# A change to a kernel

A Trainium2 kernel in raw Bass. Each change is traced through the code before it is run; then its result is given, and at the end why.

## The inputs

From the reference program:

~~~python
kernel_name = 'mk_xattn_ffn_d1_seqx_r4_e6dd6f'
~~~

The reference program's inputs, by name, type and shape:

~~~text
x: float32 [32, 128, 512]
ctx_2048: float32 [32, 128, 512]
mask_Bx1xSxS_fk0: float32 [32, 1, 128, 128]
L0_xattn_Wq: float32 [512, 512]
L0_xattn_Wk: float32 [512, 512]
L0_xattn_Wv: float32 [512, 512]
L0_xattn_Wo: float32 [512, 512]
L0_xattn_gate: float32 [1, 32, 1, 1]
L0_ffn_router_w: float32 [8, 512]
L0_ffn_w1: float32 [8, 704, 512]
L0_ffn_w2: float32 [8, 512, 352]
~~~

## The kernel

This version passes the check below. Parts that the changes do not touch are left out, as marked.

~~~python
from contextlib import ExitStack
import numpy as np
import concourse.bass as bass
from concourse import mybir
F32, F32R, F16 = mybir.dt.float32, mybir.dt.float32r, mybir.dt.float16
BF16, I32, U32 = mybir.dt.bfloat16, mybir.dt.int32, mybir.dt.uint32
ALU, ACT, AX = mybir.AluOpType, mybir.ActivationFunctionType, mybir.AxisListType
P = 128
NB = 32
T = NB * P
D = 512
NC_ = D // P
NH = 32
# ... lines 14 to 28 left out
OCTETS = NH // 8
RING = 5
HALVES = ((0, 0), (1, 1), (1, 0), (0, 1))
class Batch:
    def __init__(self, it, off, unroll=2):
        self.it, self.off, self.unroll = it, off, unroll
        self.n = unroll * it + off
        self.par = off % 2
# ... lines 37 to 41 left out
    def __init__(self, sem, per=1):
        self.sem, self.per = sem, per
    def at(self, batch, k=None):
        value = self.per * batch.n + (self.per if k is None else k)
        return max(value, 0) if isinstance(value, int) else value
class ListRows:
    def __init__(self, sem):
        self.sem = sem
    def at(self, batch):
        return 32 * batch.n + 16 * NE
# ... lines 52 to 56 left out
    def at(self, batch):
        value = 16 * batch.use(len(self.sems)) + 16
        return max(value, 0) if isinstance(value, int) else value
def attention_phase(nc, ctx, dram, keep):
# ... lines 61 to 64 left out
    def ev(name, per=1):
        return Event(keep["semaphores"].enter_context(nc.semaphore(name)), per)
# ... lines 67 to 71 left out
    iot, slot, tiles, ends, ex, begin, valid, at, exi, ati = keep["slots"]
    wts = keep["qkv"] + [sb("w_o", [P, NC_, 2, D], F16)]
    wq, wk, wv, wo = wts
    identr = sb("identr", [P, P], F32R)
# ... lines 76 to 81 left out
    xin = sb("xin", [P, 2, D], F32)
    xres = sb("xres", [P, 2, D], F32)
    cin = sb("cin", [P, D], F32)
    msk = sb("msk", [P, 2, P], F32)
    mskp = sb("mskp", [P, 2, 2, P], F32R)
    stat = sb("stat", [P, 2, 8], F32)
    mv = sb("mv", [P, 2, 4], F32)
    mhalf = sb("mhalf", [P, 1], F32)
    xcs = sb("xcs", [P, 2, D], F16)
    xT = sb("xT", [P, 2, NC_, P], F16)
    cT = sb("cT", [P, 2, NC_, P], F16)
    t1 = sb("t1", [P, D], F32)
    t2 = sb("t2", [P, D], F32)
    t3 = sb("t3", [P, D], F32)
    identf = t3[:, 0:P]
    qs = sb("qs", [P, NH, 4, HD], F16)
    ks = sb("ks", [P, NH, 4, HD], F16)
    aks = sb("aks", [P, NH, 4, HD], F16)
    qkk = sb("qkk", [P, RING, 3, 4, P], F16)
    vv = sb("vv", [P, 2, 2, NH, VW], F32)
    mx = sb("mx", [P, 4, PAIRS], F32)
    mr = sb("mr", [P, 4, PAIRS], F32)
    mp = sb("mp", [P, 2, P], BF16)
    mT = sb("mT", [P, 2, P], BF16)
    pr = sb("pr", [P, 2, 4, P], F32)
    avT = sb("avT", [P, 4, P], F32)
    rc = sb("rc", [P, 2, 8], F32)
    part2 = sb("part2", [P, 2, 8, HD], F32)
    on = sb("on", [P, D], F32)
    nat = sb("nat", [P, D], F32)
    oT = sb("oT", [P, 2, NC_, P], F16)
    x2 = sb("x2", [P, D], F32)
    ohs = sb("ohs", [P, 2, D], F16)
    hT = sb("hT", [P, 2, NC_, P], F16)
    rwf = sb("rwf", [P, NC_, NE], F32)
    rw = sb("rw", [P, NC_, 2, NE], F16)
    lg = sb("lg", [P, NE], F32)
    top = sb("top", [P, 8], F32)
    key = sb("key", [P, 2, NE], F32)
    lowest = sb("lowest", [P, 2], F32)
    gap = sb("gap", [P, 4], F32)
    w2nd = sb("w2nd", [P, 1], F32)
    iota8 = sb("iota8", [P, NE], F32)
    ebase = sb("ebase", [P, NE], F32)
    oh = sb("oh", [P, 2, NE], F32)
    sel = sb("sel", [P, NE], BF16)
    unsel = sb("unsel", [P, NE], F32)
    wsel = sb("wsel", [P, NE], F32)
    tok = sb("tok", [P, 2], F32)
    chosen = sb("chosen", [P, 2, NE], F32)
    place = sb("place", [P, 2], F32)
    pos = sb("pos", [P, NE], F32)
    posi = sb("posi", [P, NE], I32)
    row = sb("row", [P, NE, 2], F32)
    st = [ps(f"st{k}", [P, 4, P], F32) for k in range(2)]
    av = [ps(f"av{k}", [P, 4, P], F32) for k in range(2)]
    ma = [ps(f"ma{k}", [P, 512], F32) for k in range(2)]
    md = [ps(f"md{k}", [P, 512], F32) for k in range(2)]
    sm = [bank[:, :].rearrange("p (a n) -> p a n", a=4) for bank in md]
    def half(bank):
        return bank[:, :].bitcast(F16).rearrange("p (a n) -> p a n", a=8)
    x_in, c_in, m_in, w_in = ld("x_in", 2), ld("c_in", 1), ld("m_in", 2), ld("w_in", 1)
    xr_in = ld("xr_in", 2)
    out_st, h2_st = ld("out_st", 1), ld("h2_st", 1)
    list_st, list_held, list_pad = ListRows(ev("list_st").sem), ev("list_held"), ld("list_pad", 1)
    pad_on, pad_c = ev("pad_on"), ev("pad_c")
    const_in, wt_in = ld("const_in", 1), [ld(f"wt_in{k}", 1) for k in range(4)]
    pool_c, dve_c, act_c = ev("pool_c"), ev("dve_c"), ev("act_c")
    iot_d = ev("iot_d")
    wt_hi, wt_lo = ev("wt_hi"), ev("wt_lo")
    x_part = ev("x_part", 2)
    x_ve, x_rs, x_n = (ev(n) for n in ("x_ve", "x_rs", "x_n"))
    x_hi, x_lo, x_tp, x_T = ev("x_hi"), ev("x_lo"), ev("x_tp"), ev("x_T")
    c_hi, c_lo = ev("c_hi"), ev("c_lo")
    ak_p, av_p, q_p, k_p, v_p = (ev(n) for n in ("ak_p", "av_p", "q_p", "k_p", "v_p"))
    ak_hi, ak_lo, av_v, v_v = ev("ak_hi"), ev("ak_lo"), ev("av_v"), ev("v_v")
    q_t1, q_t2, q_r, q_hi, q_lo = (ev(n) for n in ("q_t1", "q_t2", "q_r", "q_hi", "q_lo"))
    k_t1, k_t2, k_r, k_hi, k_lo = (ev(n) for n in ("k_t1", "k_t2", "k_r", "k_hi", "k_lo"))
    m_hi, m_lo = ev("m_hi"), ev("m_lo")
    w_hi, w_lo = ev("w_hi"), ev("w_lo")
    stk_t, stk_o = ev("stk_t", GROUPS), ev("stk_o", GROUPS)
    s_mask = ev("s_mask", GROUPS)
    s_pe = [ev("s_pe_even", GROUPS), ev("s_pe_odd", GROUPS)]
    s_max = [ev("s_max_even", GROUPS), ev("s_max_odd", GROUPS)]
    m_part, mp3, mp_t, m_T = ev("m_part", 4), ev("mp3"), ev("mp_t"), ev("m_T")
    t_pe, p_ex, av_pe, n_o = ev("t_pe", 2 * GROUPS), ev("p_ex", 2 * GROUPS), ev("av_pe", 2 * GROUPS), ev("n_o", 4)
    v_T, v_back = ev("v_T", 4), ev("v_back", 4)
    n_rc, n_rg, n_o2 = (ev(n, 4) for n in ("n_rc", "n_rg", "n_o2"))
    tg_r = sb("tg_r", [P, OCTETS, 2, 4], F32)
    o_hi, o_lo, o_tp, o_T, o_p, x_2 = (ev(n) for n in ("o_hi", "o_lo", "o_tp", "o_T", "o_p", "x_2"))
    h_part = ev("h_part", 2)
    h_ve, h_rs, h_n, h_hi, h_lo = (ev(n) for n in ("h_ve", "h_rs", "h_n", "h_hi", "h_lo"))
    h_tp, h_T, r_p, r_lg = (ev(n) for n in ("h_tp", "h_T", "r_p", "r_lg"))
    r_pick = ev("r_pick", 10)
    r_gap, r_ex, r_weigh = ev("r_gap"), ev("r_ex"), ev("r_weigh", 3)
    r_sel, r_wsel, r_row = (ev(n) for n in ("r_sel", "r_wsel", "r_row"))
    f_p, f_c, f_pos, f_cnt, f_step = ev("f_p"), ev("f_c"), ev("f_pos"), ev("f_cnt"), ev("f_step", 4)
    block = ctx.enter_context(nc.Block())
    A0 = Batch(0, 0)
    def whole(n):
        return isinstance(n.n, int) and n.n == 0
    def walk(eng, step, first, last):
        def near(b, lacks):
            step(b, *(None if d in lacks else b.shift(d) for d in (-2, -1, 1, 2)))
        first(Batch(0, 0))
        for n in range(NB):
            b = Batch(0, n)
            near(b, [d for d in (-2, -1, 1, 2) if not 0 <= n + d < NB])
        last(Batch(0, NB - 1))
    def place_of(n, o):
        k = OCTETS * n.n + o
        return k % RING, Batch(0, (k - RING) // OCTETS), (k - RING) % OCTETS
    def heads(t):
        return t[:, :].rearrange("p (h d) -> p h d", d=HD)
    def twice(t):
        return heads(t).unsqueeze(2).to_broadcast([P, NH, 2, HD])
    def slice_of(n, part):
        return w1s[:, bass.ds(n.n, 1), part, :].rearrange("p a n -> p (a n)")
    def m_bank():
        return md[0][:, :].bitcast(BF16)[:, 0:2 * P].rearrange(
            "p (a n) -> p a n", a=2)
    @block.sync
    def _(sp):
        def load_x(n):
            source = dram["x"](n)
            sp.wait_ge(x_n.sem, x_n.at(n.shift(-2)))
            sp.dma_start(xin[:, n.par, :], source).then_inc(x_in.sem(n), 16)
        def load_residual(n):
            source = dram["x"](n)
            sp.wait_ge(x_2.sem, x_2.at(n.shift(-2)))
            sp.dma_start(xres[:, n.par, :], source).then_inc(xr_in.sem(n), 16)
        def load_c(n):
            source = dram["ctx"](n)
            sp.wait_ge(c_lo.sem, c_lo.at(n.shift(-1)))
            sp.dma_start(cin[:, :], source).then_inc(c_in.sem(n), 16)
        def load_m(n):
            source = dram["mask"](n)
            sp.wait_ge(m_lo.sem, m_lo.at(n.shift(-2)))
            for bank_read in s_max:
                sp.wait_ge(bank_read.sem, bank_read.at(n.shift(-2)))
            sp.dma_start(msk[:, n.par, :], source).then_inc(m_in.sem(n), 16)
        def load_w(n):
            source = dram["w1"](n)
            sp.wait_ge(w_lo.sem, w_lo.at(n.shift(-1)))
            sp.dma_start(wst[:, :], source).then_inc(w_in.sem(n), 16)
        def store(n):
            out, h2 = dram["out"](n), dram["h2"](n)
            sp.wait_ge(x_2.sem, x_2.at(n))
            sp.dma_start(out, x2[:, :]).then_inc(out_st.sem(n), 16)
            sp.wait_ge(h_lo.sem, h_lo.at(n))
            sp.wait_ge(h_hi.sem, h_hi.at(n))
            sp.dma_start(h2, ohs[:, :, :].rearrange("p a n -> p (a n)")).then_inc(h2_st.sem(n), 16)
        for k, n in enumerate((0, 1, 2, 3)):
            stage = keep["stage"](n)
            sp.dma_start(stage, dram["w"][n]).then_inc(wt_in[n].sems[0], 16)
            if k == 0:
                load_c(A0)
                load_x(A0)
                load_m(A0)
                sp.dma_start(rope[:, :, :], dram["rope"]).then_inc(const_in.sems[0], 16)
                sp.dma_start(tg[:, :], dram["gate"].to_broadcast([P, NH])).then_inc(const_in.sems[0], 16)
                sp.dma_start(rwf[:, :, :], dram["router"]).then_inc(const_in.sems[0], 16)
        load_w(A0)
        sp.wait_ge(pad_on.sem, 1)
        sp.dma_start(dram["lists"].rearrange("(k q) n -> k (q n)", k=P), on[:, :]).then_inc(list_pad.sem(A0), 16)
        load_x(A0.shift(1))
# ... lines 248 to 269 left out
    def _(pool):
# ... lines 271 to 341 left out
        def paths_added(n, o):
            gate = tg_r[:, o, :, :].rearrange("p r j -> p (r j)").unsqueeze(2).to_broadcast([P, 8, HD])
# ... lines 344 to 391 left out
    def _(act):
# ... lines 393 to 401 left out
        act.activation(tg_r[:, :, :, :], tg[:, :].rearrange("p (o j r) -> p o r j", o=OCTETS, r=2),
# ... lines 403 to 419 left out
        def adapter_values(n):
            act.wait_ge(av_p.sem, av_p.at(n))
            act.wait_ge(av_pe.sem, av_pe.at(n.shift(-2)))
            act.activation(vv[:, n.par, 1, :, 0:HD], heads(ma[1]), ACT.Copy, scale=1 / WS).then_inc(av_v.sem, 1)
        def mask_hi(n):
            act.wait_ge(m_in.sem(n), m_in.at(n))
            act.wait_ge(t_pe.sem, t_pe.at(n.shift(-2)))
            act.activation(mskp[:, n.par, 0, :], msk[:, n.par, :], ACT.Copy).then_inc(m_hi.sem, 1)
# ... lines 428 to 435 left out
        def own_values(n):
            act.wait_ge(v_p.sem, v_p.at(n))
            act.wait_ge(av_pe.sem, av_pe.at(n.shift(-2)))
            act.activation(vv[:, n.par, 0, :, 0:HD], heads(ma[0]), ACT.Copy, scale=1 / WS).then_inc(v_v.sem, 1)
# ... lines 440 to 446 left out
        def exps(n, u):
# ... lines 448 to 450 left out
            act.activation(pr[:, r, :, :], st[r][:, :, :], ACT.Exp).then_inc(p_ex.sem, 1)
# ... lines 452 to 566 left out
    def _(dve):
# ... lines 568 to 571 left out
        def mask_lo(n):
            dve.wait_ge(m_hi.sem, m_hi.at(n))
            dve.tensor_tensor(mskp[:, n.par, 1, :], msk[:, n.par, :], mskp[:, n.par, 0, :].bitcast(F32),
                              ALU.subtract).then_inc(m_lo.sem, 1)
# ... lines 576 to 578 left out
        def stats_x(n):
            dve.wait_ge(x_in.sem(n), x_in.at(n))
            dve.bn_stats(stat[:, 0, 0:6], xin[:, n.par, :]).then_inc(x_part.sem, 1)
# ... lines 582 to 586 left out
        def norm_x(n):
# ... lines 588 to 590 left out
            dve.tensor_scalar(nat[:, :], xin[:, n.par, :], mv[:, 0, 0:1], mv[:, 0, 3:4], ALU.subtract,
# ... lines 592 to 594 left out
        for bank in av:
            dve.memset(bank[:, :, :], 0.0)
        dve.tensor_copy(ident16[:, :], identf).then_inc(dve_c.sem, 1)
        dve.tensor_copy(identr[:, :], identf).then_inc(dve_c.sem, 1)
# ... lines 599 to 619 left out
        def rotate(n, tab, bank, t, proj, e1, e2, free):
            dve.wait_ge(proj.sem, proj.at(n))
            free()
            cos = rope[:, tab, :].unsqueeze(1).to_broadcast([P, NH, HD])
            dve.tensor_tensor(heads(t), heads(bank), cos, ALU.mult).then_inc(e1.sem, 1)
            for j in range(2):
                a, z = slice(8 * j, 8 * j + 8), slice(8 - 8 * j, 16 - 8 * j)
                sin = rope[:, tab + 1, a].unsqueeze(1).to_broadcast([P, NH, HD // 2])
# ... lines 628 to 641 left out
        def maxima(n, t):
            for k in range(2 * (t % 2), 2 * (t % 2) + 2):
                (path, r), o = HALVES[k], t // 2
                dve.wait_ge(s_pe[r].sem, s_pe[r].at(n, 2 * o + k // 2 + 1))
                if path == 0:
                    dve.tensor_tensor(sm[r][:, :, :], sm[r][:, :, :],
                                      msk[:, n.par, :].unsqueeze(1).to_broadcast([P, 4, P]),
                                      ALU.add).then_inc(s_mask.sem, 1)
                    dve.wait_ge(s_mask.sem, s_mask.at(n, 2 * o + r + 1))
                dve.tensor_reduce(mx[:, 2 * path + r, 4 * o:4 * o + 4], sm[r][:, :, :], AX.X,
                                  ALU.max).then_inc(s_max[r].sem, 1)
        def neg_max(n, b=None):
# ... lines 654 to 656 left out
            rows = mp[:, :, :].rearrange("q a (r k p) -> q (a r) k p", r=2, k=4)
            p3 = [rows[:, :, k, :] for k in range(3)]
# ... lines 659 to 672 left out
        def normal(n, o):
# ... lines 674 to 679 left out
            dve.tensor_tensor(part2[:, :, :, :], bank[:, :, :, 0:HD],
                              rc[:, :, :].unsqueeze(3).to_broadcast([P, 2, 8, HD]), ALU.mult).then_inc(n_o2.sem, 1)
# ... lines 682 to 684 left out
        def residual(n):
# ... lines 686 to 688 left out
            dve.scalar_tensor_tensor(out=x2[:, :], in0=md[1][:, :], scalar=1 / WS, in1=xres[:, n.par, :],
# ... lines 690 to 738 left out
        def router_weights(n):
            dve.wait_ge(r_ex.sem, r_ex.at(n))
            dve.tensor_scalar(gap[:, 2:3], gap[:, 1:2], 1.0, None, ALU.add).then_inc(r_weigh.sem, 1)
            if whole(n):
# ... lines 743 to 747 left out
                dve.tensor_copy(row[:, :, :].bitcast(I32)[:, :, 0], tok[:, 0:1].to_broadcast([P, NE]))
# ... lines 749 to 752 left out
            else:
                dve.wait_ge(list_st.sem, list_st.at(n.shift(-1)))
                dve.tensor_copy(row[:, 0:2, :].bitcast(I32)[:, :, 0],
                                tok[:, 0:1].to_broadcast([P, 2])).then_inc(r_weigh.sem, 1)
# ... lines 757 to 760 left out
        def router_rows(n):
# ... lines 762 to 770 left out
            else:
                dve.tensor_tensor(pos[:, :], pos[:, :], ebase[:, :], ALU.add).then_inc(f_step.sem, 1)
                dve.wait_ge(f_step.sem, f_step.at(n, 1))
                dve.tensor_tensor(chosen[:, :, :], oh[:, :, :], pos[:, :].unsqueeze(1).to_broadcast([P, 2, NE]),
# ... lines 775 to 851 left out
        def experts_slots():
# ... lines 853 to 864 left out
            table(dve.tensor_copy(steps[:, 1:NE, :], steps[:, 0:1, :].to_broadcast([P, NE - 1, T // P])))
            table(dve.tensor_tensor(steps[:, :, :], count[:, :].unsqueeze(2).to_broadcast([P, NE, T // P]),
# ... lines 867 to 869 left out
            table(dve.tensor_tensor(past[:, :, :], ends[:, :].unsqueeze(1).to_broadcast([P, SLOTS, NE]),
                                    slot[:, :].unsqueeze(2).to_broadcast([P, SLOTS, NE]), ALU.is_le))
            table(dve.tensor_tensor(past2[:, :, :], past[:, :, :],
                                    tiles[:, :].unsqueeze(1).to_broadcast([P, SLOTS, NE]), ALU.mult))
            table(dve.tensor_reduce(ex[:, :], past[:, :, :], AX.X, ALU.add))
            table(dve.tensor_reduce(begin[:, :], past2[:, :, :], AX.X, ALU.add))
            table(dve.tensor_scalar(valid[:, :], ex[:, :], float(NE), None, ALU.is_lt))
            table(dve.tensor_tensor(ex[:, :], ex[:, :], valid[:, :], ALU.mult))
            table(dve.tensor_tensor(at[:, :], slot[:, :], begin[:, :], ALU.subtract))
            table(dve.scalar_tensor_tensor(out=at[:, :], in0=ex[:, :], scalar=float(T // P), in1=at[:, :],
                                           op0=ALU.mult, op1=ALU.add))
            table(dve.tensor_copy(exi[:, :], ex[:, :]))
            table(dve.tensor_tensor(ati[:, :], at[:, :], valid[:, :], ALU.mult))
            assert made[0] == TAB
        walk(dve, step, first, last)
    @block.tensor
    def _(pe):
        def transposes(bank, src):
            for part in range(2):
                for c in range(NC_):
                    i = pe.transpose(half(bank)[:, part * NC_ + c, :], src[:, part, c * P:(c + 1) * P], ident16[:, :])
            return i
        def project(bank, xt, w, cols=D):
            for n in range(len(TERMS) * NC_):
                (a, z), c = TERMS[n // NC_], n % NC_
                i = pe.matmul(bank[:, 0:cols], xt[:, a, c, :], w[:, c, z, :], start=(n == 0), stop=(n == 11))
            return i
        def wait_weight(k):
            pe.wait_ge(wt_lo.sem, k)
        def x_turn(n):
            pe.wait_ge(x_hi.sem, x_hi.at(n))
            pe.wait_ge(x_lo.sem, x_lo.at(n))
            pe.wait_ge(v_v.sem, v_v.at(n.shift(-1)))
            transposes(ma[0], xcs).then_inc(x_tp.sem, 1)
        def q(n):
            pe.wait_ge(x_T.sem, x_T.at(n))
            project(ma[0], xT, wq).then_inc(q_p.sem, 1)
        def k(n):
            pe.wait_ge(av_v.sem, av_v.at(n.shift(-1)))
            project(ma[1], xT, wk).then_inc(k_p.sem, 1)
        def ak(n):
            pe.wait_ge(c_hi.sem, c_hi.at(n))
            pe.wait_ge(c_lo.sem, c_lo.at(n))
            pe.wait_ge(k_t1.sem, k_t1.at(n))
            pe.wait_ge(k_t2.sem, k_t2.at(n))
            project(ma[1], cT, wk).then_inc(ak_p.sem, 1)
        def v(n):
            pe.wait_ge(stk_o.sem, stk_o.at(n, GROUPS - 1))
            project(ma[0], xT, wv).then_inc(v_p.sem, 1)
        def avp(n):
            pe.wait_ge(stk_o.sem, stk_o.at(n))
            project(ma[1], cT, wv).then_inc(av_p.sem, 1)
        def turn_pairs(src, bank, at, p0, count):
            for p in range(count):
                pair = src[:, 2 * (p0 + p):2 * (p0 + p) + 2, :, :].rearrange("q h a d -> q (h a d)")
                i = pe.transpose(half(bank)[:, at + p, :], pair, ident16[:, :])
            return i
        def stack(n, g):
            if g == 0:
                pe.wait_ge(q_lo.sem, q_lo.at(n))
                pe.wait_ge(k_lo.sem, k_lo.at(n))
                pe.wait_ge(ak_lo.sem, ak_lo.at(n))
                pe.wait_ge(f_cnt.sem, f_cnt.at(n.shift(-3)))
            if g >= 2:
                pe.wait_ge(stk_o.sem, stk_o.at(n, g - 1))
            turn_pairs(qs, ma[g % 2], 0, 2 * g, 2)
            turn_pairs(ks, ma[g % 2], 2, 2 * g, 2)
            turn_pairs(aks, ma[g % 2], 4, 2 * g, 2).then_inc(stk_t.sem, 1)
        def half_scores(n, o, k):
            path, r = HALVES[k]
            slot, rows = place_of(n, o)[0], slice(64 * r, 64 * r + 64)
            pe.wait_ge(stk_o.sem, stk_o.at(n, 2 * o + 2))
            pe.wait_ge(s_max[r].sem, s_max[r].at(n, 2 * o + k // 2))
            if o == 0 and k < 2:
                pe.wait_ge(r_lg.sem, r_lg.at(n.shift(-2)))
            for j in range(4):
                i = pe.matmul(sm[r][:, j, :], qkk[rows, slot, 0, j, :], qkk[rows, slot, 1 + path, j, :],
                              start=True, stop=True)
            i.then_inc(s_pe[r].sem, 1)
        def scores(n, t):
            for k in range(2):
                half_scores(n, t // 2, 2 * (t % 2) + k)
        def max_turn(n):
            pe.wait_ge(mp3.sem, mp3.at(n))
            for path in range(2):
                i = pe.transpose(m_bank()[:, path, :], mp[:, path, :], ident_bf[:, :])
            i.then_inc(mp_t.sem, 1)
        def scores_T(n, w):
            o, path = w // 2, w % 2
            slot = place_of(n, o)[0]
            if w == 0:
                pe.wait_ge(m_T.sem, m_T.at(n))
                pe.wait_ge(m_lo.sem, m_lo.at(n))
                pe.wait_ge(m_hi.sem, m_hi.at(n))
# ... lines 964 to 974 stand in the diff
                    pe.matmul(st[r][:, j, :], qkk[rows, slot, 1 + path, j, :], qkk[rows, slot, 0, j, :],
                              start=(path == 1 and j == 0), stop=False, skip_group_check=True)
            for j in range(4):
                for r in range(2):
                    rows, p = slice(64 * r, 64 * r + 64), 4 * o + j
                    i = pe.matmul(st[r][:, j, :], hsel[rows, p:p + 1].to_broadcast([64, P]), mT[rows, path, :],
                                  start=False, stop=(j == 3), skip_group_check=True)
                    if j == 3:
                        i.then_inc(t_pe.sem, 1)
        def values(n, u):
            o, path, r = u // 4, u // 2 % 2, u % 2
            pe.wait_ge(p_ex.sem, p_ex.at(n, u + 1))
            if u == 0:
                pe.wait_ge(av_v.sem, av_v.at(n))
                pe.wait_ge(v_v.sem, v_v.at(n))
            if u % 4 == 0:
                pe.wait_ge(n_o2.sem, n_o2.at(n, u // 4 - 1))
            for j in range(4):
                i = pe.matmul(av[o % 2][VC * j:VC * j + VW, 2 * path + r, :], vv[:, n.par, path, 8 * o + 2 * j + r, :],
                              pr[:, r, j, :], start=True, stop=True)
            i.then_inc(av_pe.sem, 1)
        def values_back(n, o):
            pe.wait_ge(v_T.sem, v_T.at(n, o + 1))
            for k in range(4):
                i = pe.transpose(av[o % 2][:, k, :], avT[:, k, :], identr[:, :].bitcast(F32))
            i.then_inc(v_back.sem, 1)
        def out_turn(n):
            pe.wait_ge(o_hi.sem, o_hi.at(n))
            pe.wait_ge(o_lo.sem, o_lo.at(n))
            transposes(md[0], ohs).then_inc(o_tp.sem, 1)
        def out_project(n):
            pe.wait_ge(o_T.sem, o_T.at(n))
            project(md[1], oT, wo).then_inc(o_p.sem, 1)
        def h_turn(n):
            pe.wait_ge(h_lo.sem, h_lo.at(n))
            pe.wait_ge(h_hi.sem, h_hi.at(n))
            transposes(md[0], ohs).then_inc(h_tp.sem, 1)
        def router(n):
            pe.wait_ge(h_T.sem, h_T.at(n))
            project(md[1], hT, rw, NE).then_inc(r_p.sem, 1)
        def places(n, query_batch=None):
            pe.wait_ge(r_sel.sem, r_sel.at(n))
            pe.wait_ge(f_cnt.sem, f_cnt.at(n.shift(-1)))
            if query_batch:
                pe.wait_ge(q_t1.sem, q_t1.at(query_batch))
                pe.wait_ge(q_t2.sem, q_t2.at(query_batch))
            pe.matmul(ma[0][:, 0:NE], tri[:, :], sel[:, :], start=True, stop=True)
            pe.matmul(ma[0][:, NE:2 * NE], ones[:, :], sel[:, :], start=True, stop=True).then_inc(f_p.sem, 1)
        def step(b, c, d, n, m):
            if n:
                k(n)
            scores_T(b, 0)
            if d:
                out_turn(d)
            if n:
                ak(n)
            values(b, 0)
            values(b, 1)
            scores_T(b, 1)
            if d:
                out_project(d)
            if c:
                places(c, n)
            values(b, 2)
            values(b, 3)
            scores_T(b, 2)
            if n:
                stack(n, 0)
            values(b, 4)
            if n:
                stack(n, 1)
            values(b, 5)
            scores_T(b, 3)
            values_back(b, 0)
            if n:
                stack(n, 2)
            values(b, 6)
            if d:
                h_turn(d)
            if n:
                stack(n, 3)
            values(b, 7)
            if d:
                router(d)
            scores_T(b, 4)
            if n:
                scores(n, 0)
            values(b, 8)
            if n:
                scores(n, 1)
                stack(n, 4)
            values(b, 9)
            scores_T(b, 5)
            if n:
                scores(n, 2)
                stack(n, 5)
            values(b, 10)
            values_back(b, 1)
            if n:
                scores(n, 3)
            values(b, 11)
            scores_T(b, 6)
            if n:
                stack(n, 6)
                scores(n, 4)
            values(b, 12)
            if n:
                stack(n, 7)
                scores(n, 5)
            values(b, 13)
            scores_T(b, 7)
            values_back(b, 2)
            if n:
                v(n)
                scores(n, 6)
            values(b, 14)
            if m:
                x_turn(m)
            values(b, 15)
            if n:
                avp(n)
                scores(n, 7)
            values_back(b, 3)
            if m:
                q(m)
            if n:
                max_turn(n)
        def first(n):
            pe.wait_ge(dve_c.sem, 1)
            x_turn(n)
            wait_weight(1)
            q(n)
            wait_weight(2)
            k(n)
            ak(n)
            for g in range(4):
                stack(n, g)
            for t in range(GROUPS):
                if t in (2, 3, 4, 5):
                    stack(n, t + 2)
                scores(n, t)
            wait_weight(4)
            pe.wait_ge(dve_c.sem, 4)
            v(n)
            x_turn(n.shift(1))
            avp(n)
            q(n.shift(1))
            max_turn(n)
        def last(n):
            out_turn(n)
            out_project(n)
            places(n.shift(-1))
            h_turn(n)
            router(n)
            places(n)
        walk(pe, step, first, last)
def expert_phase(nc, ctx, dram, keep):
    def sb(name, shape, dt):
        return ctx.enter_context(nc.sbuf_tensor(name, shape, dt))
    def ps(name, shape, dt):
        return ctx.enter_context(nc.psum_tensor(name, shape, dt))
    def sem(name):
        return keep["semaphores"].enter_context(nc.semaphore(name))
    def ev(name, per=1):
        return Event(sem(name), per)
    w1s, count, ident16, held = keep["w1s"], keep["count"], keep["ident16"], keep["held"]
    tab = keep["tab"]
    iot, slot, tiles, ends, ex, begin, valid, at, exi, ati = keep["slots"]
    KF = len(FCH)
    w2f = keep["w2f"] + [sb("w2f3", [P, KF, D], F32)]
    w2s = sb("w2s", [P, NE, KF, 2, D], F16)
    lrow = sb("lrow", [P, LB, 2], F32)
    wrow = sb("wrow", [P, 2], F32)
    hg = sb("hg", [P, 2, 2, D], F16)
    hgT = sb("hgT", [P, 2, 2, NC_, P], F16)
    sg = sb("sg", [P, F], F32)
    ya = sb("ya", [P, F], F32)
    yp = sb("yp", [P, 2, F], F16)
    yT = sb("yT", [P, 2, KF, P], F16)
    yo = [sb(f"yo{k}", [P, D], F32) for k in range(LB)]
    dst = sb("dst", [P, LB], I32)
    y1 = [[ps(f"y1_{k}{j}", [P, 512], F32) for j in range(2)] for k in range(2)]
    px = ps("px", [P, 8, P], F16)
    py = ps("py", [P, 8, P], F16)
    y2 = [ps(f"y2_{k}", [P, 512], F32) for k in range(2)]
    w2_in = keep["w2_in"]
    w2_hi, w2_lo = ev("w2_hi"), ev("w2_lo")
# ... lines 1162 to 1164 left out
    gather_held = ev("gather_held")
    add_held = ev("add_held")
    w_row, g_tp, g_T, gate_p, up_p, g_silu, y_a, y_hi, y_lo, y_tp, y_T, y_p, y_o = (
        ev(n) for n in ("w_row", "g_tp", "g_T", "gate_p", "up_p", "g_silu", "y_a", "y_hi", "y_lo", "y_tp",
# ... lines 1169 to 1202 left out
    def _(pool):
        def gather(s):
# ... lines 1205 to 1208 left out
            pool.indirect_dma_start(
                out=hg[:, s.par, :, :].rearrange("p a n -> p (a n)"), out_offset=None, in_=dram["h2_rows"],
# ... lines 1211 to 1233 left out
    def _(act):
        def rows_turned(s):
            act.wait_ge(g_tp.sem, g_tp.at(s))
            act.wait_ge(up_p.sem, up_p.at(s.shift(-2)))
            act.activation(hgT[:, s.par, :, :, :].rearrange("p a c n -> p (a c) n"), px[:, :, :],
# ... lines 1239 to 1245 left out
        def step(s, is_first, is_last):
            act.wait_ge(gate_p.sem, gate_p.at(s))
            act.wait_ge(y_a.sem, y_a.at(s.shift(-1)))
            act.activation(sg[:, :], y1[s.par][0][:, 0:F], ACT.Silu, scale=1 / WS).then_inc(g_silu.sem, 1)
# ... lines 1250 to 1258 left out
        def expert_out(s):
# ... lines 1260 to 1262 left out
            act.activation(yo[s.off % LB][:, :], y2[s.par][:, :], ACT.Copy, scale=wrow[:, s.par:s.par + 1]
# ... lines 1264 to 1266 left out
    def _(dve):
# ... lines 1268 to 1273 left out
        def step(s, is_first, is_last):
# ... lines 1275 to 1278 left out
            dve.scalar_tensor_tensor(out=wrow[:, s.par:s.par + 1], in0=lrow[:, s.off % LB, 1:2],
# ... lines 1280 to 1285 left out
            dve.scalar_tensor_tensor(out=ya[:, :], in0=y1[s.par][1][:, 0:F], scalar=YS / WS, in1=sg[:, :],
# ... lines 1287 to 1291 left out
            for part in range(2):
                dve.tensor_copy(yT[:, part, 0:2, :], py[:, KF * part:KF * part + 2, :])
                i = dve.tensor_copy(yT[0:96, part, 2, :], py[0:96, KF * part + 2, :])
# ... lines 1295 to 1297 left out
    def _(pe):
        def turn_rows(s):
            pe.wait_ge(g_in.sem(s), g_in.at(s))
            pe.wait_ge(g_T.sem, g_T.at(s.shift(-1)))
            for part in range(2):
                for c in range(NC_):
                    i = pe.transpose(px[:, part * NC_ + c, :], hg[:, s.par, part, c * P:(c + 1) * P], ident16[:, :])
            i.then_inc(g_tp.sem, 1)
        def inner(s, j, e):
# ... lines 1307 to 1309 left out
            for a, z in TERMS:
                for c in range(NC_):
                    w = w1s[:, bass.ds(e * NC_ + c, 1), z, j * F:(j + 1) * F].rearrange("p a n -> p (a n)")
                    i = pe.matmul(y1[s.par][j][:, 0:F], hgT[:, s.par, a, c, :], w, start=(n == 0), stop=(n == 11))
                    n += 1
            i.then_inc((gate_p, up_p)[j].sem, 1)
        def turn_inner(s):
            pe.wait_ge(y_hi.sem, y_hi.at(s))
            pe.wait_ge(y_lo.sem, y_lo.at(s))
            for part in range(2):
                for k, (f0, fn) in enumerate(FCH):
                    i = pe.transpose(py[0:fn, KF * part + k, :], yp[:, part, f0:f0 + fn], ident16[:, :])
            i.then_inc(y_tp.sem, 1)
        def outer(s, e):
# ... lines 1324 to 1326 left out
            for a, z in TERMS:
                for k, (f0, fn) in enumerate(FCH):
                    w = w2s[0:fn, bass.ds(e, 1), k, z, :].rearrange("p a n -> p (a n)")
                    i = pe.matmul(y2[s.par][:, :], yT[0:fn, a, k, :], w, start=(n == 0), stop=(n == 8))
# ... lines 1331 to 1422 left out
~~~

## The check

Each version is built for the chip and then run in the instruction-level simulator with its race detector on. The run must end, and the outputs must be finite and agree with the reference within bounds. A version can fail by a data race, a semaphore race, a deadlock, NaN or inf, wrong values, a read of memory that it has not written, or a refusal by the build. The simulator fills memory that was never written with NaN and refuses most reads of bytes that still belong to an earlier tile.

## Change 1, to the kernel above

~~~diff
--- before.py
+++ after.py
@@ -964,11 +964,13 @@
             else:
                 pe.wait_ge(p_ex.sem, p_ex.at(n, 2 * w))
             if path == 0:
-                for r in range(2):
+                for swap in range(2):
                     for part in range(2):
-                        pe.matmul(st[r][:, :, :], mskp[:, n.par, part, :],
-                                  identr[:, :].unsqueeze(1).to_broadcast([P, 4, P]), start=(part == 0), stop=False,
-                                  skip_group_check=True)
+                        for r in range(2):
+                            rows = slice(64 * (r ^ swap), 64 * (r ^ swap) + 64)
+                            pe.matmul(st[r][:, :, rows], mskp[rows, n.par, part, :],
+                                      identr[rows, rows].unsqueeze(1).to_broadcast([64, 4, 64]), start=(part == 0),
+                                      stop=False, skip_group_check=True)
             for j in range(4):
                 for r in range(2):
                     rows = slice(64 * r, 64 * r + 64)
~~~

### Trace

1. The diff has one hunk, in `scores_T`, under `if path == 0`.
   - The loop order becomes `swap`, `part`, `r`.
   - Each matmul contracts 64 rows of `mskp` and `identr` instead of 128, and writes a 64-column slice in each of the four j blocks of `st[r]`.
   - `start=(part == 0)` and `stop=False` stay, now issued eight times rather than four.
   - Touched: banks `st[0]`, `st[1]`, SBUF `mskp`, `identr`. No semaphore changes.

2. Are the shapes legal?
   - Stationary `mskp[rows, n.par, part, :]` is [64, 128], so the output has 128 partitions.
   - Moving `identr[rows, rows]` unsqueezed and broadcast is [64, 4, 64], 256 columns.
   - Output `st[r][:, :, rows]` is [128, 4, 64] fp32 with step 128 between blocks, inside the bank of 4*128*4 = 2048 bytes.
   - Both operands start at partition 0 or at partition 64 together, which are permitted row-tile starts. Both are F32R.
   - Nothing illegal appears here.

3. Is the algebra right? For `rows` = 64:128, output column q in 64..127 receives the sum over p in 64..127 of mskp[p, k] * I[p, q] = mskp[q, k]. The lower slice is the same with 0..63. The identity's off-diagonal quarters are zero, so two slices tile the old [128, 4, 128] result. Each slice on its own is correct, with part 0 plus part 1 rebuilding the mask.

4. Run the loops for o=0, w=0:
   - swap 0, part 0: r=0 writes st[0] columns 0:64 from rows 0:64, start=True; r=1 writes st[1] columns 64:128 from rows 64:128, start=True.
   - swap 0, part 1: same places, start=False, adding the low half.
   - swap 1, part 0: r=0 writes st[0] columns 64:128, start=True; r=1 writes st[1] columns 0:64, start=True.
   - swap 1, part 1: same places, start=False.

   Every j block of each bank therefore gets both column halves.

5. What does the second start=True do to the first half? The Trainium skill's PSUM page says a first matmul clears the written bits of the whole 2 KiB bank on every quadrant the output touches, leaving the data. M is 128, so all four quadrants of st[0] are cleared at swap 1, part 0, and only columns 64:128 get their bits set again. Columns 0:64 of st[0] hold correct mask values with clear bits. In st[1] the same happens to columns 64:128.

6. Does a later matmul depend on those bits? The next is `pe.matmul(st[r][:, j, :], qkk[rows, slot, 1 + path, j, :], ...)` with `start=(path == 1 and j == 0)`. For path 0 this is False for j = 0, 1, 2, 3. In st[0], block j, columns 64:128 add onto the mask, while columns 0:64 find clear bits and overwrite it. The `hsel` matmul, `start=False`, then adds the negated maximum everywhere, since by then all bits are set. So even-side heads lose the mask for queries 0..63 and odd-side heads for queries 64..127. This occurs for every octet w = 0, 2, 4, 6 and every batch. `skip_group_check=True` asks for the group check to be skipped here.

7. What reaches the output? `exps` takes `ACT.Exp` of the whole bank into `pr`, and `values` multiplies `pr` with `vv` into `av`. DVE's `maxima` still adds `msk` before the row maximum, so the subtracted maximum belongs to masked scores while half the exponents are of unmasked ones. Forbidden keys acquire ordinary weights. The exponent argument is the score excess over the masked maximum. Overflow would need an excess near 88, and no printed line points to one. The mask's contents are not shown; only an all-zero mask (or one constant along each row) could hide the loss.

8. Could row tiles collide in one bank? st[0] is written from row tile 0, then from row tile 64 at swap 1. Between them stands the tile-64 matmul into st[1], which occupies the same rows as the next one. Likewise tile 64 into st[1] and tile 0 into st[1] are separated by tile 64 into st[0]. After the block, tile 0 into st[0] follows tile 0 into st[1]. The pairing keeps neighbours in different banks. The tensor engine page has matmuls start and end in order, though drain overlap across row tiles is not firmly excluded. A conflict remains possible, not certain.

9. Other orderings: `m_T`, `m_lo`, `m_hi` waits at w == 0 still precede the reads of `mskp`, and `mask_hi` waits on `t_pe` of two batches before, incremented after these reads. Bank reuse still passes through the `p_ex` wait. All bytes of both banks are written before `Exp`, so no unwritten read and no new wait cycle arise.

10. Weighing: the bit clearing in step 5 is deterministic on every schedule and spoils half the path-0 scores with finite numbers. The row-tile conflict is only a possibility. The forecast is finite outputs that disagree with the reference.

Verdict before the run: it gives wrong values (chance of passing: 4 in 100).

### Result

The version failed with a data race.

~~~text
PsumBankConflict: PSUM bank conflict (core 0): PE WRITE(st0) and the earlier PE WRITE(st0) both use PSUM bank 0, partitions 0-31, and nothing orders them: the earlier instruction is PE instruction #217 and engine PE is only synchronized with PE instructions through #202. PSUM collision: two Tensor Engine matmuls from different row tiles (stationary operands at SBUF partitions 0 and 64, tiling mode 64x128) write the same PSUM bank quadrant (partitions 0-127 and 0-127) without ordering. The PE array runs different row tiles of one tiling mode concurrently; on trn2 this is NRT error 1004 (PSUM_COLLISION) at 4 or more fp32 columns per matmul and silently wrong sums at 1-2 columns.
Prior Instruction I-12636 :  PE Matmult out=[dt.float32@st0_set:[[512, 128], [128, 4], [1, 64]]] in=[dt.float32r@identr_set:[[128, 64], [0, 4], [1, 64]], dt.float32r@mskp_set+128:[[512, 64], [1, 128]]] start_tensor_calc=False stop_tensor_calc=False tile_size=(64, 128) tile_position=(0, 0) 
Current Instruction I-12638 :  PE Matmult out=[dt.float32@st0_set+64:[[512, 128], [128, 4], [1, 64]]] in=[dt.float32r@identr_set+8256:[[128, 64], [0, 4], [1, 64]], dt.float32r@mskp_set+32768:[[512, 64], [1, 128]]] start_tensor_calc=True stop_tensor_calc=False tile_size=(64, 128) tile_position=(64, 0) 
~~~

## Trying a fix

Step 8 left the row-tile conflict only possible; the message decides it. Prior I-12636 is swap 0, part 1, r=0: tile position (0, 0) into st0. Current I-12638 is swap 1, part 0, r=0: tile position (64, 0) into st0+64. One matmul into st1 between them orders nothing, and PE is synchronized only through #202, short of #217. The line `rows = slice(64 * (r ^ swap), ...)` sets this off. After swap 1 the `qkk` matmul puts tile 64*r back on `st[r]`, the same slip. A repair can await completed writes at both changes of tile; a PE semaphore does so and keeps the paired 64-row matmuls. The second start of step 5 must go as well, since it clears the first half's bits.

~~~diff
--- before.py
+++ after.py
@@ -166,4 +166,5 @@
     m_part, mp3, mp_t, m_T = ev("m_part", 4), ev("mp3"), ev("mp_t"), ev("m_T")
     t_pe, p_ex, av_pe, n_o = ev("t_pe", 2 * GROUPS), ev("p_ex", 2 * GROUPS), ev("av_pe", 2 * GROUPS), ev("n_o", 4)
+    mask_pe = ev("mask_pe", 4 * OCTETS)
     v_T, v_back = ev("v_T", 4), ev("v_back", 4)
     n_rc, n_rg, n_o2 = (ev(n, 4) for n in ("n_rc", "n_rg", "n_o2"))
@@ -969,7 +970,10 @@
                         for r in range(2):
                             rows = slice(64 * (r ^ swap), 64 * (r ^ swap) + 64)
-                            pe.matmul(st[r][:, :, rows], mskp[rows, n.par, part, :],
-                                      identr[rows, rows].unsqueeze(1).to_broadcast([64, 4, 64]), start=(part == 0),
-                                      stop=False, skip_group_check=True)
+                            i = pe.matmul(st[r][:, :, rows], mskp[rows, n.par, part, :],
+                                          identr[rows, rows].unsqueeze(1).to_broadcast([64, 4, 64]),
+                                          start=(swap == 0 and part == 0), stop=False, skip_group_check=True)
+                            if part == 1:
+                                i.then_inc(mask_pe.sem, 1)
+                    pe.wait_ge(mask_pe.sem, mask_pe.at(n, 4 * o + 2 * swap + 2))
             for j in range(4):
                 for r in range(2):
~~~

Each swap ends with two increments and a wait counting both, so four per octet and 16 per batch match `4 * OCTETS`. Swap 1 and the `qkk` matmuls then follow completed writes. Only the first matmul per bank clears bits; the other half overwrites clear bits and later matmuls add. The awaited increments are already issued, so no wait cycle arises. One more semaphore should fit. The remaining risk is another left-out limit on the narrow F32R matmuls. Chance of passing: 88 in 100.

The patched version passed the check.

The pass shows that the check accepts both waits and the single `start` together; neither was tested alone, and the version was not run on a chip. The patch cures the fault by awaiting completion at both changes of tile. It gives up overlap between the swaps and into the scores. The forecast's "Only the first matmul per bank clears bits" holds within the mask block; for path 1, `start=(path == 1 and j == 0)` clears them too.

## Why change 1 failed

The deciding rule is in the message and in the Trainium skill's PSUM page: different row tiles may not write one bank quadrant at once, and software must synchronise them. Disjoint columns do not help. Before the change the mask matmuls took all 128 rows, and the 64-row matmuls gave each bank a single row tile.

The second rule is that of step 5. The run stopped before values were compared, so its effect was not seen.

At 256 columns, error 1004 is a real chip risk. Whether this exact pair overlaps in time was not measured.

The trace in hindsight. Step 8 went wrong in its weighing. It found both row tiles writing `st[0]`, then said "A conflict remains possible, not certain", relying on neighbours in different banks. The check asks whether something orders the two writes, and no `wait_ge` stands between `swap` 0 and `swap` 1. The printed loop showed that on every schedule.

Step 8 also looked only at the nearest neighbour after the block. The last mask write into `st[0]` is from rows 64:128 and the last into `st[1]` from rows 0:64, so each bank's first `qkk` matmul changes its row tile again with no wait.

Step 10 therefore ranked the faults wrongly, since the race is met at the matmul itself, before any output is compared. The bit clearing of steps 5 and 6 is sound by the PSUM page, though its effect on the output was not run. The patched version does not have it: in the mask block only `swap` 0, `part` 0 starts, and the other half then overwrites and adds.

To carry over. When a full-height matmul is split into row tiles, list for each PSUM bank and quadrant the row tile of every write, scores that follow included. Wherever the writes pass from one row tile to another of the same tiling mode, require that the earlier write is known to be complete, by a wait or an explicit drain there or by one that already orders the two, and keep `start` to the first write of the group into that bank and quadrant.
